# A change to a kernel

A Trainium2 kernel in raw Bass. Each change is traced through the code before it is run; then its result is given, and at the end why.

## The inputs

The reference program's inputs, by name, type and shape:

~~~text
L0_attn_x: float32 [8, 256, 256]
L0_attn_w_qkv: float32 [768, 256]
L0_attn_w_lr: float32 [6, 256]
L0_attn_w_o: float32 [256, 256]
L0_attn_w0: float32 [2, 128, 128]
L0_attn_w1: float32 [2, 128, 128]
L0_attn_w2: float32 [2, 128, 128]
L0_attn_o_norm_w: float32 [128]
L0_ffn_gate_w: float32 [16, 256]
L0_ffn_w13: float32 [16, 352, 256]
L0_ffn_w2: float32 [16, 256, 176]
L0_ffn_sw13: float32 [704, 256]
L0_ffn_sw2: float32 [256, 352]
L0_c: float32 [8, 256]
L0_wmod: float32 [256, 1536]
~~~

## The kernel

This version passes the check below. Parts that the changes do not touch are left out, as marked.

~~~python
import math
import struct
from contextlib import ExitStack
import concourse.bass as bass
from concourse import mybir
F32 = mybir.dt.float32
F32R = mybir.dt.float32r
BF16 = mybir.dt.bfloat16
ALU = mybir.AluOpType
ACT = mybir.ActivationFunctionType
AX = mybir.AxisListType
P = 128
B, L, D = 8, 256, 256
T = B * L
NT = T // P
TPB = L // P
BLK = 512
NBLK = T // BLK
KC = D // P
NH, HD = 2, 128
QKV = 3 * D
NLR = 3 * NH
NMAT = B * NH * 3
# ... lines 24 to 29 left out
CPG = 5
# ... lines 31 to 34 left out
LN_EPS = 1e-5
L2_EPS = 1e-5
BASE_LR = 0.01
BASE_LR_INV = BASE_LR + math.log(-math.expm1(-BASE_LR))
NS_COEFFS = [(4.0848, -6.8946, 2.927), (3.9505, -6.3029, 2.6377), (3.7418, -5.5913, 2.3037),
             (2.8769, -3.1427, 1.2046), (2.8366, -3.0525, 1.2012)]
NS_STEPS = len(NS_COEFFS)
SA, CA, GA, SB_, CB, GB = range(6)
# ... lines 43 to 47 left out
NS = [tuple(as_bf16(v) for v in abc) for abc in NS_COEFFS]
def build(nc, x_d, c_d, wmod_d, qkvw_d, w02_d, w1_d, wnat_d, wo_d, onw_d, gate_d, sel_d, ident_d, moew_d, out_d):
    ctx = ExitStack()
    with ctx:
# ... lines 52 to 61 left out
        def sb(name, shape, dt):
            n = 1
            for s in shape[1:]:
                n *= s
            return at(name, shape, dt, region(n * (2 if dt == BF16 else 4)))
        K16 = T * 2 * 4
# ... lines 68 to 71 left out
        R_qT = region(K16)
        R_kT = region(K16)
        R_vT = region(K16)
        R_dw = region(NMAT * P * 4)
        R_x1T = R_kT + NMAT * P * 4
        R_tmp = region(32768)
# ... lines 78 to 80 left out
        qk = at("qk", [P, 2 * NH, NT, P], F32, R_q)
        v = at("v", [P, NH, NT, P], F32, R_v)
        qT = at("qT", [P, NH, T], F32, R_qT)
        kT = at("kT", [P, NH, T], F32, R_kT)
        vT = at("vT", [P, NH, T], F32, R_vT)
        h1T = at("h1T", [P, KC, T], F32, R_dw)
        dw = at("dw", [P, NMAT, P], F32, R_dw)
        X = at("X", [P, NMAT, P], BF16, R_q)
        WT = at("WT", [P, NMAT, P], F32, R_kT)
        h2T = at("h2T", [P, KC, T], F32, R_qT)
        x1T = at("x1T", [P, KC, T], F32, R_x1T)
        h2hi = at("h2hi", [P, KC, T], F32R, R_x1T + K16)
        assert R_x1T + 2 * K16 == R_dw + NMAT * P * 4
        h2lo = at("h2lo", [P, KC, T], F32R, R_q)
        wog = at("wog", [P, B, NH, D], F32, R_wo)
        whi = [at("whi0", [P, CPG, WCOLS], F32R, R_k), at("whi1", [P, CPG, WCOLS], F32R, R_wo)]
        wlo = [at("wlo0", [P, CPG, WCOLS], F32R, R_v), at("wlo1", [P, CPG, WCOLS], F32R, R_x)]
        def carve(start, names):
            made, where = [], start
            for name, shape, dt in names:
                n = 2 if dt == BF16 else 4
                for s in shape[1:]:
                    n *= s
# ... lines 104 to 117 stand in the diff
        s_sb, hid, dhb, dgb, kl0, kl2, vl1 = ([tb[i], tb[7 + i]] for i in range(7))
        sg, u = tb[14], tb[15]
        (XT, Ar, Br), end = carve(R_tmp, [
            ("XT", [P, NMAT, P], BF16), ("Ar", [P, 2, BLK], BF16), ("Br", [P, 2, BLK], BF16)])
        assert end <= R_wo
        (g_sb, gh, osq, oT), end = carve(R_tmp, [
            ("g_sb", [P, 2, NH, L], F32), ("gh", [P, 2, NH, L], F32), ("osq", [P, 2, NH, L], F32), ("oT", [P, 2, NH, L], F32)])
        assert end <= R_tmp + 20480
        (ex, pe, top8, rep, msk, cmb, r1, r2, c3), end = carve(R_tmp, [
# ... lines 127 to 129 left out
        (sgm, am, pm, ahi, alo), end = carve(R_kT, [
            ("sgm", [P, 2, BLK], F32), ("am", [P, 2, BLK], F32), ("pm", [P, 3, BLK], F32)] + [
            ("ahi", [P, 3, BLK], F32R), ("alo", [P, 2, BLK], F32R)])
        assert end <= R_x1T
        (raw,), end = carve(R_tmp + 20480, [("raw", [P, 2, WCOLS], F32)])
        assert end <= R_wo
        ident = sb("ident", [P, P], F32)
        identb = sb("identb", [P, P], BF16)
        aI = sb("aI", [P, NS_STEPS, P], BF16)
# ... lines 139 to 145 left out
        scT = sb("scT", [P, KC, B], F32)
        modc = sb("modc", [P, 6, KC, B], F32)
        gab = sb("gab", [P, KC, B], F32)
        gsg = sb("gsg", [P, KC, B], F32)
        onw = sb("onw", [P, 1], F32)
# ... lines 151 to 161 stand in the diff
        lrs = sb("lrs", [P, NT, NLR], F32)
        lrq = sb("lrq", [P, NT, NLR], F32)
        lrp = sb("lrp", [P, NT, NLR], F32)
        lr = sb("lr", [P, NT, NLR], F32)
        fss = sb("fss", [P, NMAT], F32)
        fnb = sb("fnb", [P, NMAT], BF16)
        finv = sb("finv", [P, NMAT], F32)
# ... lines 169 to 175 stand in the diff
        oss = sb("oss", [P, NT * NH], F32)
        rr = sb("rr", [P, NT * NH], F32)
        mx = sb("mx", [P, NT], F32)
        sm = sb("sm", [P, NT], F32)
        junk = sb("junk", [P, P], F32)
        banks = [ctx.enter_context(nc.psum_tensor(f"ps{i}", [P, 2 * BLK], F32)) for i in range(4)]
# ... lines 182 to 191 stand in the diff
            "f_ps", "f_sd", "f_b", "f_inv", "x_init", "t_ps", "t_sb", "a_ps", "a_sb", "b_ps", "b_sb", "x_ps", "x_sb",
            "w_ok", "wt_ps", "wt_sb", "rss_ok", "ws_chain", "w_scale",
            "gh_ps", "g_ok", "gh_ok", "o_ps", "o_ok", "osq_ok", "oss_ps", "oss_v", "rr_ok", "y_ps", "x1a", "x1_ok",
            "x1t_ps", "x1t_ok", "stat2", "agg2", "var2", "rs2_ok", "xn2_ok", "tr2_ps", "h2_ok", "hi_ok", "lo_ok",
            "lg_ps", "rt", "rt_ex", "c3_ok", "c3_ps", "c3T_ok",
            "w_hi", "w_prep", "e_up", "e_sg", "e_a", "e_p", "e_hi", "e_lo", "e_dn", "y_acc")}
        block = ctx.enter_context(nc.Block())
        def bc(ap, n):
            return ap.to_broadcast(list(ap.shape[:-1]) + [n])
# ... lines 201 to 207 left out
            return bank(4 + i).rearrange("p (m d) -> p m d", d=P)
        def xt_ps(m):
            return bank(6 + m % 2).bitcast(BF16)[:, 0:BLK].rearrange("p (a d) -> p a d", d=P)
        def c3_ps(blk):
            return bank(4 + blk % 2).bitcast(BF16)[0:SPLITS * CROWS, 0:BLK]
# ... lines 213 to 220 stand in the diff
            sp.dma_start(sel[:, :, :], sel_d).then_inc(S["ld_sel"], 16)
            sp.wait_ge(S["dw_ps"], B)
            for j in range(CH):
                if j >= 2:
                    sp.wait_ge(S["w_prep"], j - 1)
                sp.dma_start(raw[:, j % 2, :], moew_d[:, j, :]).then_inc(S[f"ld_raw{j % 2}"], 16)
            for i in range(NBLK):
                sp.wait_ge(S["y_acc"], 2 * KC * ((NWG - 1) * NBLK + i + 1))
                sp.dma_start(out_d[:, :, i * BLK:(i + 1) * BLK], x1T[:, :, i * BLK:(i + 1) * BLK]).then_inc(S["st_out"], 16)
            sp.wait_ge(S["st_out"], 16 * NBLK)
        @block.gpsimd
        def _(po):
# ... lines 233 to 242 stand in the diff
                i, t = b % 2, b * TPB
                if b >= 2:
                    po.wait_ge(S["dw_ps"], b - 1)
                for h in range(NH):
                    for dst, j in ((kl0, 0), (kl2, 2)):
                        out = dst[i][:, :, :].rearrange("p (t h) d -> p t h d", h=NH)[:, :, h, :]
                        po.tensor_tensor(out, qk[:, NH + h, t:t + TPB, :], bc(lr[:, t:t + TPB, 3 * h + j:3 * h + j + 1], P),
                                         ALU.mult).then_inc(S["b_kl"], 1)
                po.wait_ge(S["b_u"], b + 1)
                po.tensor_tensor(u[:, :, :], s_sb[i][:, :, :], u[:, :, :], ALU.subtract).then_inc(S["b_ds"], 1)
            def split_weights(j):
                wg, c = divmod(j, CPG)
                if c == 0:
                    if wg == 0:
                        po.wait_ge(S["x_init"], NGRP)
                        po.wait_ge(S["dw_ps"], B)
                    elif wg == 1:
                        po.wait_ge(S["y_ps"], NT)
                        po.wait_ge(S["tr2_ps"], B)
                    else:
                        po.wait_ge(S["e_dn"], (wg - 1) * NBLK * CPG)
                po.wait_ge(S[f"ld_raw{j % 2}"], 16 * (j // 2 + 1))
                po.tensor_copy(whi[wg % 2][:, c, :], raw[:, j % 2, :]).then_inc(S["w_hi"], 1)
                po.wait_ge(S["w_hi"], j + 1)
                po.tensor_tensor(wlo[wg % 2][:, c, :], raw[:, j % 2, :], whi[wg % 2][:, c, :].bitcast(F32),
                                 ALU.subtract).then_inc(S["w_prep"], 1)
            for j in range(CPG):
                split_weights(j)
            for g in range(NGRP):
                po.wait_ge(S["x_sb"], NGRP * (NS_STEPS - 1) + g + 1)
                wv = dw[:, g * MPG:(g + 1) * MPG, :]
                po.tensor_tensor(wv, wv, X[:, g * MPG:(g + 1) * MPG, :], ALU.add).then_inc(S["w_ok"], 1)
# ... lines 275 to 289 stand in the diff
                b = s - 1
                if b >= 0:
                    po.wait_ge(S["oss_v"], b + 1)
                    po.tensor_tensor(rr[:, 4 * b:4 * b + 4], oss[:, 4 * b:4 * b + 4], mhalf[:, :], ALU.pow).then_inc(S["rr_ok"], 1)
                if s + 2 < B:
                    row_scales(s + 2)
                if b >= 0:
                    t = TPB * b
                    po.wait_ge(S["var2"], b + 1)
                    po.tensor_tensor(rstd[:, t:t + TPB], var2[:, t:t + TPB], mhalf[:, 0:TPB], ALU.pow).then_inc(S["rs2_ok"], 1)
            for j in range(CPG, CH):
# ... lines 301 to 345 stand in the diff
                    m = b * 6 + h * 3
                    if h == 0:
                        ac.wait_ge(S["dw_ps"], b + 1)
                    ac.activation(dw[:, m:m + 3, :], bank(6 + h)[:, 0:3 * P].rearrange("p (a d) -> p a d", d=P),
                                  ACT.Copy).then_inc(S["dw_sb"], 1)
            def grad_squares(b):
                ac.wait_ge(S["xb_ok"], b + 1)
                for m in range(b * 6, b * 6 + 6):
                    if m:
                        ac.wait_ge(S["f_ss"], m)
                    ac.activation(junk[:, :], X[:, m, :], ACT.Square, bias=zero[:, :], accum_out=fss[:, m:m + 1]).then_inc(S["f_ss"], 1)
            for b in range(B):
# ... lines 358 to 361 left out
                ac.activation(s_sb[i][:, :, :], gate_ps(i), ACT.Sigmoid, bias=zero[:, :]).then_inc(S["sig"], 1)
# ... lines 363 to 376 left out
            ac.activation(fnb[:, :], bank(0)[:, 0:NMAT], ACT.Sqrt, bias=zero[:, :]).then_inc(S["f_sd"], 1)
            for g in range(NGRP):
                ac.wait_ge(S["t_ps"], g + 1)
                ac.activation(XT[:, g * MPG:(g + 1) * MPG, :], xt_ps(g), ACT.Copy).then_inc(S["t_sb"], 1)
            for r in range(NGRP * NS_STEPS + 2):
                n = r
                if n < NGRP * NS_STEPS:
# ... lines 384 to 386 left out
                    ac.activation(Ar[:, n % 2, :], bank(n % 2), ACT.Copy, scale=NS[n // NGRP][1]).then_inc(S["a_sb"], 1)
                n = r - 2
                if n >= 0:
                    g = n % NGRP
                    ac.wait_ge(S["x_ps"], n + 1)
                    ac.activation(X[:, g * MPG:(g + 1) * MPG, :], bank(4 + n % 2).rearrange("p (a d) -> p a d", d=P),
                                  ACT.Copy).then_inc(S["x_sb"], 1)
            def row_squares(b):
                ac.wait_ge(S["w_ok"], (6 * b + 5) // MPG + 1)
                for m in range(6 * b, 6 * b + 6):
                    if m:
                        ac.wait_ge(S["rss_ok"], m)
                    ac.activation(junk[:, :], dw[:, m, :], ACT.Square, bias=zero[:, :], accum_out=rows[:, m:m + 1]).then_inc(S["rss_ok"], 1)
            row_squares(0)
            row_squares(1)
            for s in range(B + 3):
                b = s - 1
                if 0 <= b < B:
# ... lines 405 to 407 left out
                    ac.activation(osq[:, b % 2, :, :], oT[:, b % 2, :, :], ACT.Square, bias=zero[:, :]).then_inc(S["osq_ok"], 1)
                b = s
                if b < B:
                    ac.wait_ge(S["gh_ps"], b + 1)
                    ac.wait_ge(S["w_scale"], b + 1)
                    if b >= 2:
                        ac.wait_ge(S["gh_ok"], NH * (b - 1))
                    for h in range(NH):
                        ac.activation(g_sb[:, b % 2, h, :], bank(2)[:, h * L:(h + 1) * L], ACT.Silu,
                                      scale=wsc[:, b, 3 * h:3 * h + 1], bias=zero[:, :]).then_inc(S["g_ok"], 1)
                b = s - 3
                if b >= 0:
# ... lines 420 to 425 stand in the diff
                    ac.wait_ge(S["h2_ok"], KC * (b + 1))
                    ac.activation(h2hi[:, :, tok], h2T[:, :, tok], ACT.Copy).then_inc(S["hi_ok"], 1)
                for b in (2 * s + 2, 2 * s + 3):
                    if b < B:
                        row_squares(b)
                b = s - 2
                if 0 <= b < B:
                    ac.wait_ge(S["x1t_ps"], b + 1)
                    ac.wait_ge(S["rss_ok"], NMAT)
                    ac.activation(x1T[:, :, b * L:(b + 1) * L], bank(6).rearrange("p (c t) -> p c t", c=KC), ACT.Copy).then_inc(S["x1t_ok"], 1)
            ac.wait_ge(S["rt"], 2)
            ac.activation(ex[:, :, :], ex[:, :, :], ACT.Exp, bias=zero[:, :]).then_inc(S["rt_ex"], 1)
            for blk in range(NBLK):
                ac.wait_ge(S["c3_ps"], blk + 1)
                ac.activation(c3T[:, blk * BLK:(blk + 1) * BLK], c3_ps(blk), ACT.Copy).then_inc(S["c3T_ok"], 1)
            NU = NWG * NBLK * CPG
            def high(n):
# ... lines 443 to 445 left out
                ac.activation(ahi[:, n % 3, :], pm[:, n % 3, :], ACT.Copy).then_inc(S["e_hi"], 1)
            for n in range(NU):
# ... lines 448 to 450 left out
                ac.activation(sgm[:, n % 2, :], bank(n % 2), ACT.Silu, bias=zero[:, :]).then_inc(S["e_sg"], 1)
                if n >= 1:
                    high(n - 1)
            high(NU - 1)
# ... lines 455 to 515 stand in the diff
                pe_.wait_ge(S["b_dg"], b + 1)
                pe_.wait_ge(S["b_kl"], 4 * (b + 1))
                pe_.wait_ge(S["b_vl"], 4 * (b + 1))
                if b >= 1:
                    pe_.wait_ge(S["dw_sb"], NH * b)
                for h in range(NH):
                    for j, (left, right) in enumerate(((dgb, kl0), (vl1, hid), (dhb, kl2))):
                        for tl in range(TPB):
                            last = mm(bank(6 + h)[:, j * P:(j + 1) * P], left[i][:, tl * NH + h, :], right[i][:, tl * NH + h, :],
                                      start=(tl == 0), stop=(tl == TPB - 1))
                last.then_inc(S["dw_ps"], 1)
            for b in range(B):
                i = b % 2
                if b < 2:
                    pe_.wait_ge(S["at_sb_v"], NBLK * NH)
                    pe_.wait_ge(S["at_sb_a"], 2 * NBLK * NH)
# ... lines 532 to 544 left out
            mm(bank(0)[:, 0:NMAT], ones[:, :], fss[:, :], start=True, stop=True).then_inc(S["f_ps"], 1)
# ... lines 546 to 673 left out
            def down(n):
                wg, blk, c = n // (NBLK * CPG), n // CPG % NBLK, n % CPG
# ... lines 676 to 684 left out
            def up(n):
                wg, blk, c = n // (NBLK * CPG), n // CPG % NBLK, n % CPG
# ... lines 687 to 689 left out
                if wg == 0 and c == 0:
                    pe_.wait_ge(S["lo_ok"], BLK // L * (blk + 1))
# ... lines 692 to 700 left out
            def combine(n):
                wg, blk, c = n // (NBLK * CPG), n // CPG % NBLK, n % CPG
                mm(bank(4 + n % 2), sel[:, wg * CPG + c, :], c3T[:, blk * BLK:(blk + 1) * BLK], start=True, stop=True).then_inc(S["e_up"], 1)
# ... lines 704 to 706 left out
            for blk in range(NBLK):
                if blk >= 2:
                    pe_.wait_ge(S["c3T_ok"], blk - 1)
                for i in range(4):
                    last = pe_.transpose(c3_ps(blk)[:, i * P:(i + 1) * P], c3[:, blk * 4 + i, :], identb[:, :])
                last.then_inc(S["c3_ps"], 1)
            pe_.wait_ge(S["c3T_ok"], NBLK)
            pe_.wait_ge(S["ld_sel"], 16)
# ... lines 715 to 722 left out
        def _(ve):
            ve.memset(zero[:, :], 0.0).then_inc(S["const"], 1)
            ve.memset(eps[:, :], LN_EPS).then_inc(S["const"], 1)
            ve.memset(ones[:, :], 1.0).then_inc(S["const"], 1)
# ... lines 727 to 749 stand in the diff
                ve.wait_ge(done, base + 2)
# ... lines 751 to 797 stand in the diff
                nonlocal n_c
                n_c += 1
                ins.then_inc(S["lr_c"], 1)
                ve.wait_ge(S["lr_c"], n_c)
            step(ve.tensor_scalar(lrp[:, :, :], lra[:, :, :], 2.0, None, ALU.add))
            step(ve.reciprocal(lrp[:, :, :], lrp[:, :, :]))
            step(ve.tensor_tensor(lrs[:, :, :], lra[:, :, :], lrp[:, :, :], ALU.mult))
            step(ve.tensor_tensor(lrq[:, :, :], lrs[:, :, :], lrs[:, :, :], ALU.mult))
            step(ve.tensor_scalar(lrp[:, :, :], lrq[:, :, :], 1.0 / 15, None, ALU.mult))
            for k in (13, 11, 9, 7, 5, 3):
                step(ve.scalar_tensor_tensor(out=lrp[:, :, :], in0=lrp[:, :, :], scalar=1.0 / k, in1=lrq[:, :, :], op0=ALU.add, op1=ALU.mult))
# ... lines 809 to 818 stand in the diff
            for b in range(B):
                i = b % 2
                ve.wait_ge(S["sig"], b + 1)
                if b >= 2:
# ... lines 823 to 825 left out
                ve.tensor_tensor(sg[:, :, :], s_sb[i][:, :, :], gate_ps(i), ALU.mult).then_inc(S["b_sg"], 1)
                ve.wait_ge(S["b_sg"], b + 1)
                ve.scalar_tensor_tensor(out=u[:, :, :], in0=s_sb[i][:, :, :], scalar=-1.0, in1=sg[:, :, :], op0=ALU.add, op1=ALU.mult).then_inc(S["b_u"], 1)
                ve.tensor_tensor(hid[i][:, :, :], sg[:, :, :], hid_ps(i), ALU.mult).then_inc(S["b_hid"], 1)
                ve.tensor_tensor(dhb[i][:, :, :], sg[:, :, :], dh_ps(i), ALU.mult).then_inc(S["b_dhb"], 1)
                ve.wait_ge(S["b_ds"], b + 1)
                ve.tensor_tensor(dgb[i][:, :, :], u[:, :, :], hid_ps(i), ALU.mult).then_inc(S["b_t"], 1)
                ve.wait_ge(S["b_t"], b + 1)
                ve.tensor_tensor(dgb[i][:, :, :], dgb[i][:, :, :], dh_ps(i), ALU.mult).then_inc(S["b_dg"], 1)
# ... lines 835 to 838 left out
            ve.tensor_scalar(fnb[:, :], fnb[:, :], 1e-7, None, ALU.add).then_inc(S["f_b"], 1)
            ve.wait_ge(S["f_b"], 1)
            ve.reciprocal(finv[:, :], fnb[:, :]).then_inc(S["f_inv"], 1)
            ve.wait_ge(S["f_inv"], 1)
            for g in range(NGRP):
                Xg = X[:, g * MPG:(g + 1) * MPG, :]
                ve.tensor_tensor(Xg, Xg, bc(finv[:, g * MPG:(g + 1) * MPG].rearrange("p (a o) -> p a o", o=1), P), ALU.mult).then_inc(S["x_init"], 1)
            NR = NGRP * NS_STEPS
            for r in range(NR + 5):
                n = r - 1
                if 0 <= n < NR:
# ... lines 850 to 853 left out
                    ve.scalar_tensor_tensor(out=Br[:, n % 2, :], in0=bank(2 + n % 2), scalar=c_ / (b_ * b_), in1=Ar[:, n % 2, :],
                                            op0=ALU.mult, op1=ALU.add).then_inc(S["b_sb"], 1)
# ... lines 856 to 865 left out
            for s in range(B + 3):
                b = s - 1
                if 0 <= b < B:
# ... lines 869 to 871 left out
                    for h in range(NH):
                        ve.tensor_scalar(oT[:, b % 2, h, :], bank(4)[:, h * L:(h + 1) * L], wsc[:, b, 3 * h + 1:3 * h + 2],
                                         None, ALU.mult).then_inc(S["o_ok"], 1)
                b = s
                if b < B:
                    ve.wait_ge(S["w_scale"], b + 1)
                    if b >= 2:
                        ve.wait_ge(S["o_ps"], b - 1)
                    for h in range(NH):
                        ve.wait_ge(S["g_ok"], NH * b + h + 1)
                        ve.scalar_tensor_tensor(out=gh[:, b % 2, h, :], in0=bank(3)[:, h * L:(h + 1) * L], scalar=wsc[:, b, 3 * h + 2:3 * h + 3],
                                                in1=g_sb[:, b % 2, h, :], op0=ALU.mult, op1=ALU.mult).then_inc(S["gh_ok"], 1)
                b = s - 1
                if 0 <= b < B:
                    cols = slice(4 * b, 4 * b + 4)
                    ve.wait_ge(S["oss_ps"], b + 1)
                    ve.tensor_scalar(oss[:, cols], bank(7)[:, cols], 1.0 / HD, LN_EPS, ALU.mult, ALU.add).then_inc(S["oss_v"], 1)
                b = s - 2
                if 0 <= b < B:
                    ve.wait_ge(S["rs2_ok"], b + 1)
                    ve.wait_ge(S["x1t_ps"], b + 1)
                    for t in range(b * TPB, (b + 1) * TPB):
                        ve.tensor_scalar(x[:, t, :], x[:, t, :], mv[:, t, 0:1], rstd[:, t:t + 1], ALU.subtract, ALU.mult).then_inc(S["xn2_ok"], 1)
                b = s - 1
                if 0 <= b < B:
                    ve.wait_ge(S["rr_ok"], b + 1)
                    tiles = range(b * TPB, (b + 1) * TPB)
                    for h, done in enumerate(("x1a", "x1_ok")):
                        for t in tiles:
                            ve.wait_ge(S["y_ps"] if h == 0 else S["x1a"], t + 1)
                            ve.scalar_tensor_tensor(out=x[:, t, :], in0=bank(5 * (t % TPB))[:, h * D:(h + 1) * D], scalar=rr[:, t * NH + h:t * NH + h + 1],
                                                    in1=x[:, t, :], op0=ALU.mult, op1=ALU.add).then_inc(S[done], 1)
                    for t in tiles:
                        ve.wait_ge(S["x1_ok"], t + 1)
                        ve.bn_stats(st[:, t, :], x[:, t, :]).then_inc(S["stat2"], 1)
# ... lines 907 to 910 left out
                    ve.tensor_scalar(var2[:, b * TPB:(b + 1) * TPB], mv[:, b * TPB:(b + 1) * TPB, 1], LN_EPS, None, ALU.add).then_inc(S["var2"], 1)
# ... lines 912 to 959 left out
            def add_y(q):
                blk = q % NBLK
# ... lines 962 to 983 left out
def kernel(**inputs):
# ... lines 985 to 991 left out
    wnat = np.stack([m[h] for h in range(NH) for m in (w0, w1, w2)], 1)
# ... lines 993 to 1027 left out
~~~

## The check

Each version is built for the chip and then run in the instruction-level simulator with its race detector on. The run must end, and the outputs must be finite and agree with the reference within bounds. A version can fail by a data race, a semaphore race, a deadlock, NaN or inf, wrong values, a read of memory that it has not written, or a refusal by the build. The simulator fills memory that was never written with NaN and refuses most reads of bytes that still belong to an earlier tile. The race detector takes semaphore waits and drains, with what follows from them, as order. Queue order serves between TensorE's matmuls and transposes, except in the row-tile case below; on another engine it does not order a compute instruction's write after an earlier compute instruction's read, whatever the distance. It also counts as data races, when nothing orders them, two engines on one PSUM bank and 32-partition quadrant, reads included; two matmuls from different row tiles of one tiling mode into one bank and quadrant; and two Pool instructions in which different Q7 cores both read or both write the same 16 partitions, the cores being counted from each operand's start partition. A wait on an engine's compute instruction covers its earlier compute instructions. Most reads of SBUF or PSUM bytes last written under another tensor's name are refused, padding included.

## Change 1, to the kernel above

~~~diff
--- before.py
+++ after.py
@@ -104,14 +104,12 @@
                 made.append(at(name, shape, dt, where))
                 where += (n + 31) // 32 * 32
             return made, where
-        (wmod, xn, sq, ohot, garow, gaab, gasg), end = carve(R_tmp, [
+        (wmod, xn, sq, ohot, garow, gaab, gasg, woT, wnat), end = carve(R_tmp, [
             ("wmod", [P, KC, 6 * D], F32), ("xn", [P, 4, D], F32), ("sq", [P, 2, BLK], F32), ("ohot", [B, B, P], F32),
-            ("garow", [B, D], F32), ("gaab", [B, D], F32), ("gasg", [B, D], F32)])
+            ("garow", [B, D], F32), ("gaab", [B, D], F32), ("gasg", [B, D], F32), ("woT", [P, NH, D], F32), ("wnat", [P, 6, P], F32)])
         assert end <= R_wo
-        (qkvw,), end = carve(R_qT, [("qkvw", [P, KC, QKV + NLR], F32)])
-        assert end <= R_kT
-        (woT, wnat), end = carve(end, [("woT", [P, NH, D], F32), ("wnat", [P, 6, P], F32)])
-        assert end <= R_kT
+        (qkvw,), end = carve(R_dw + K16, [("qkvw", [P, KC, QKV + NLR], F32)])
+        assert end <= R_tmp
         names = [(f"{n}{i}", [P, 4, P], F32) for i in range(2) for n in ("s_", "hid", "dhb", "dgb", "kl0", "kl2", "vl1")]
         tb, end = carve(R_tmp, names + [("sg", [P, 4, P], F32), ("u", [P, 4, P], F32)])
         assert end <= R_wo
@@ -151,11 +149,13 @@
         eps = sb("eps", [P, 1], F32)
         zero = sb("zero", [P, 1], F32)
         wss = sb("wss", [P, 6], F32)
+        wnorm = sb("wnorm", [P, 6], F32)
         st = sb("st", [P, NT, 6], F32)
         mv = sb("mv", [P, NT, 2], F32)
         rstd = sb("rstd", [P, NT], F32)
         var2 = sb("var2", [P, NT], F32)
         ss = sb("ss", [P, 2 * NH, NT], F32)
+        qkn = sb("qkn", [P, 2 * NH, NT], F32)
         rn = sb("rn", [P, 2 * NH, NT], F32)
         lrz = sb("lrz", [P, NT, NLR], F32)
         lra = sb("lra", [P, NT, NLR], F32)
@@ -169,7 +169,7 @@
         rows = sb("rows", [P, NMAT], F32)
         rowsn = sb("rowsn", [P, NMAT], F32)
         rowsi = sb("rowsi", [P, NMAT], F32)
-        half = sb("half", [P, 6], F32)
+        half = sb("half", [P, 16], F32)
         mhalf = sb("mhalf", [P, 4], F32)
         mone = sb("mone", [P, 6], F32)
         wsc = sb("wsc", [P, B, 6], F32)
@@ -182,10 +182,10 @@
         def bank(i):
             return banks[i // 2][:, (i % 2) * BLK:(i % 2 + 1) * BLK]
         S = {n: sem(n) for n in (
-            "ld_x0", "ld_x1", "ld_mod", "ld_qkv", "ld_c", "ld_wn", "ld_w", "ld_sel", "ld_raw0", "ld_raw1", "st_out",
-            "const", "silu_c", "mod_ps", "mod_sb", "mod_ok", "ohot_ok", "ga_ps", "ga_sb", "ga_ok", "gb_ps", "gb_done", "wn_ss",
-            "stat1", "stat", "sd", "rs_ok", "xn_ok", "tr_ps", "h1_ok",
-            "qkv_ps", "qk_sb", "v_sb", "sq_ok", "ss_ok", "nrm", "nrm_ok", "sc_k", "sc_q", "at_ps", "at_sb_a", "at_sb_v",
+            "ld_xa", "ld_xb", "ld_xc", "ld_mod", "ld_mod2", "ld_id", "ld_qkv", "ld_c", "ld_wn", "ld_w", "ld_sel", "ld_raw0", "ld_raw1", "st_out",
+            "const", "silu_c", "mod_ps", "mod_sb", "mod_ok", "ohot_ok", "ga_ps", "ga_sb", "ga_ok", "wo_ok", "gb_ps", "gb_done", "wn_ss", "wn_ok",
+            "stat1", "agg1", "var1", "rs_ok", "xn_ok", "tr_ps", "h1_ok",
+            "qkv_ps", "qk_sb", "v_sb", "sq_ok", "ss_ok", "nrm", "nrm_e", "nrm_ok", "sc_k", "sc_q", "at_ps", "at_sb_a", "at_sb_v",
             "lr_z", "lr_e", "lr_c", "lr_ok",
             "up_ps", "sig", "b_sg", "b_u", "b_ds", "b_dhb", "b_hid", "b_t", "b_dg", "b_kl", "b_vl", "dw_ps", "dw_sb",
             "xb_ok", "f_ss",
@@ -213,8 +213,9 @@
         @block.sync
         def _(sp):
             sp.dma_start(cT[:, :, :], c_d).then_inc(S["ld_c"], 16)
-            sp.dma_start(wmod[:, :, :], wmod_d).then_inc(S["ld_mod"], 16)
-            sp.dma_start(x[:, NT // 2:, :], x_d[:, NT // 2:, :]).then_inc(S["ld_x1"], 16)
+            sp.dma_start(x[:, 0:4, :], x_d[:, 0:4, :]).then_inc(S["ld_xa"], 16)
+            sp.dma_start(x[:, 4:8, :], x_d[:, 4:8, :]).then_inc(S["ld_xb"], 16)
+            sp.dma_start(x[:, 8:, :], x_d[:, 8:, :]).then_inc(S["ld_xc"], 16)
             sp.dma_start(w02[:, :, :], w02_d).then_inc(S["ld_w"], 16)
             sp.dma_start(w1s[:, :, :], w1_d).then_inc(S["ld_w"], 16)
             sp.dma_start(gatew[:, :, :], gate_d).then_inc(S["ld_w"], 16)
@@ -233,10 +234,24 @@
             po.dma_start(wnat[:, :, :], wnat_d).then_inc(S["ld_wn"], 16)
             po.dma_start(woT[:, :, :], wo_d).then_inc(S["ld_wn"], 16)
             po.dma_start(onw[:, :], onw_d).then_inc(S["ld_wn"], 16)
-            po.wait_ge(S["nrm_ok"], 1)
-            for t in range(NT):
-                q_t = qk[:, 0:NH, t, :]
-                po.tensor_tensor(q_t, q_t, bc(rn[:, 0:NH, t:t + 1], P), ALU.mult).then_inc(S["sc_q"], 1)
+            po.wait_ge(S["const"], 6)
+            def inverse_deviation(blk):
+                po.wait_ge(S["var1"], blk + 1)
+                po.tensor_tensor(rstd[:, blk * 4:blk * 4 + 4], var2[:, blk * 4:blk * 4 + 4], mhalf[:, :], ALU.pow).then_inc(S["rs_ok"], 1)
+            for blk in range(NBLK - 1):
+                inverse_deviation(blk)
+            po.wait_ge(S["wn_ss"], 6)
+            po.tensor_tensor(wnorm[:, :], wss[:, :], half[:, 0:6], ALU.pow).then_inc(S["wn_ok"], 1)
+            for blk in range(NBLK):
+                tiles = slice(blk * 4, blk * 4 + 4)
+                po.wait_ge(S["ss_ok"], 4 * (blk + 1))
+                po.tensor_tensor(qkn[:, :, tiles], ss[:, :, tiles], half[:, :].rearrange("p (a t) -> p a t", a=2 * NH), ALU.pow).then_inc(S["nrm"], 1)
+                po.wait_ge(S["nrm_ok"], blk + 1)
+                for t in range(blk * 4, blk * 4 + 4):
+                    q_t = qk[:, 0:NH, t, :]
+                    po.tensor_tensor(q_t, q_t, bc(rn[:, 0:NH, t:t + 1], P), ALU.mult).then_inc(S["sc_q"], 1)
+                if blk == 0:
+                    inverse_deviation(NBLK - 1)
             po.wait_ge(S["lr_ok"], 1)
             po.wait_ge(S["sc_k"], NT)
             for b in range(B):
@@ -275,15 +290,14 @@
             def row_scales(b):
                 m = slice(6 * b, 6 * b + 6)
                 po.wait_ge(S["rss_ok"], 6 * (b + 1))
-                po.tensor_tensor(rowsn[:, m], rows[:, m], half[:, :], ALU.pow).then_inc(S["ws_chain"], 1)
+                po.tensor_tensor(rowsn[:, m], rows[:, m], half[:, 0:6], ALU.pow).then_inc(S["ws_chain"], 1)
                 po.wait_ge(S["ws_chain"], 3 * b + 1)
                 po.tensor_scalar(rowsi[:, m], rowsn[:, m], L2_EPS, None, ALU.add).then_inc(S["ws_chain"], 1)
                 po.wait_ge(S["ws_chain"], 3 * b + 2)
                 po.tensor_tensor(rowsn[:, m], rowsi[:, m], mone[:, :], ALU.pow).then_inc(S["ws_chain"], 1)
                 po.wait_ge(S["ws_chain"], 3 * b + 3)
-                po.tensor_tensor(wsc[:, b, :], rowsn[:, m], wss[:, :], ALU.mult).then_inc(S["w_scale"], 1)
-            po.wait_ge(S["const"], 6)
-            po.wait_ge(S["wn_ss"], 7)
+                po.tensor_tensor(wsc[:, b, :], rowsn[:, m], wnorm[:, :], ALU.mult).then_inc(S["w_scale"], 1)
+            po.wait_ge(S["wn_ok"], 1)
             row_scales(0)
             row_scales(1)
             for s in range(B + 1):
@@ -301,45 +315,50 @@
                 split_weights(j)
         @block.scalar
         def _(ac):
-            ac.dma_start(x[:, 0:NT // 2, :], x_d[:, 0:NT // 2, :]).then_inc(S["ld_x0"], 16)
-            ac.dma_start(ident[:, :], ident_d).then_inc(S["ld_qkv"], 16)
+            ac.dma_start(wmod[:, :, 0:2 * D], wmod_d[:, :, 0:2 * D]).then_inc(S["ld_mod"], 16)
+            ac.dma_start(ident[:, :], ident_d).then_inc(S["ld_id"], 16)
             ac.dma_start(qkvw[:, :, :], qkvw_d).then_inc(S["ld_qkv"], 16)
+            ac.dma_start(wmod[:, :, 2 * D:], wmod_d[:, :, 2 * D:]).then_inc(S["ld_mod2"], 16)
             ac.wait_ge(S["const"], 3)
             ac.wait_ge(S["ld_c"], 16)
             ac.activation(scT[:, :, :], cT[:, :, :], ACT.Silu, bias=zero[:, :]).then_inc(S["silu_c"], 1)
-            ac.wait_ge(S["ld_wn"], 48)
-            for m in range(6):
-                if m:
-                    ac.wait_ge(S["wn_ss"], m)
-                ac.activation(junk[:, :], wnat[:, m, :], ACT.Square, bias=zero[:, :], accum_out=wss[:, m:m + 1]).then_inc(S["wn_ss"], 1)
-            ac.wait_ge(S["wn_ss"], 6)
-            ac.activation(wss[:, :], wss[:, :], ACT.Sqrt, bias=zero[:, :]).then_inc(S["wn_ss"], 1)
-            ac.wait_ge(S["stat"], NT)
-            ac.activation(rstd[:, :], mv[:, :, 1], ACT.Sqrt, bias=eps[:, :]).then_inc(S["sd"], 1)
-            ac.wait_ge(S["mod_ok"], 1)
-            for n in range(NBLK * KC):
-                blk, c = divmod(n, KC)
+            def h1_out(blk, c):
+                n = blk * KC + c
                 ac.wait_ge(S["tr_ps"], n + 1)
                 for i in range(BLK // L):
                     b = blk * (BLK // L) + i
-                    ac.activation(h1T[:, c, b * L:(b + 1) * L], bank(n % 4)[:, i * L:(i + 1) * L], ACT.Identity,
+                    ac.activation(h1T[:, c, b * L:(b + 1) * L], bank(n % 2)[:, i * L:(i + 1) * L], ACT.Identity,
                                   scale=modc[:, CA, c, b:b + 1], bias=modc[:, SA, c, b:b + 1]).then_inc(S["h1_ok"], 1)
-            for t in range(NT):
-                ac.wait_ge(S["qkv_ps"], t + 1)
-                ac.activation(qk[:, :, t, :], bank(4 + t % 2).rearrange("p (a d) -> p a d", d=P), ACT.Silu,
-                              bias=zero[:, :]).then_inc(S["qk_sb"], 1)
-                ac.activation(v[:, :, t, :], bank(6 + t % 2)[:, 0:NH * HD].rearrange("p (a d) -> p a d", d=P), ACT.Silu,
-                              bias=zero[:, :]).then_inc(S["v_sb"], 1)
-                ac.activation(lrz[:, t, :], bank(6 + t % 2)[:, NH * HD:NH * HD + NLR], ACT.Copy).then_inc(S["v_sb"], 1)
-            ac.wait_ge(S["ss_ok"], NT)
-            ac.activation(rn[:, :, :], ss[:, :, :], ACT.Sqrt, bias=zero[:, :]).then_inc(S["nrm"], 1)
+            def turned_out(blk, kind):
+                for h in range(NH):
+                    n = blk * 6 + kind * NH + h
+                    ac.wait_ge(S["at_ps"], n + 1)
+                    dst = (vT, kT)[kind]
+                    ac.activation(dst[:, h, blk * BLK:(blk + 1) * BLK], bank(2 + n % 2), ACT.Copy).then_inc(S["at_sb_a"], 1)
+            ac.wait_ge(S["mod_ok"], 1)
+            for c in range(KC):
+                h1_out(0, c)
+            for t in range(NT + 5):
+                blk, i = divmod(t, 4)
+                if t < NT:
+                    ac.wait_ge(S["qkv_ps"], t + 1)
+                    ac.activation(qk[:, :, t, :], bank(4 + t % 2).rearrange("p (a d) -> p a d", d=P), ACT.Silu,
+                                  bias=zero[:, :]).then_inc(S["qk_sb"], 1)
+                    ac.activation(v[:, :, t, :], bank(6 + t % 2)[:, 0:NH * HD].rearrange("p (a d) -> p a d", d=P), ACT.Silu,
+                                  bias=zero[:, :]).then_inc(S["v_sb"], 1)
+                    ac.activation(lrz[:, t, :], bank(6 + t % 2)[:, NH * HD:NH * HD + NLR], ACT.Copy).then_inc(S["v_sb"], 1)
+                if i in (1, 2) and blk + 1 < NBLK:
+                    h1_out(blk + 1, i - 1)
+                if i in (2, 3) and blk >= 1:
+                    turned_out(blk - 1, i - 2)
+                if t == 3:
+                    ac.wait_ge(S["ld_wn"], 48)
+                    for m in range(6):
+                        if m:
+                            ac.wait_ge(S["wn_ss"], m)
+                        ac.activation(junk[:, :], wnat[:, m, :], ACT.Square, bias=zero[:, :], accum_out=wss[:, m:m + 1]).then_inc(S["wn_ss"], 1)
             ac.wait_ge(S["lr_z"], 2)
             ac.activation(lra[:, :, :], lra[:, :, :], ACT.Exp, scale=-1.0, bias=zero[:, :]).then_inc(S["lr_e"], 1)
-            for n in range(2 * NBLK * NH):
-                kind, blk, h = n // (NBLK * NH), n // NH % NBLK, n % NH
-                ac.wait_ge(S["at_ps"], n + 1)
-                dst = vT if kind == 0 else kT
-                ac.activation(dst[:, h, blk * BLK:(blk + 1) * BLK], bank(n % 4), ACT.Copy).then_inc(S["at_sb_a"], 1)
             ac.wait_ge(S["lr_ok"], 1)
             def grads_out(b):
                 for h in range(NH):
@@ -420,6 +439,7 @@
                     tok = slice(b * L, (b + 1) * L)
                     ac.wait_ge(S["tr2_ps"], b + 1)
                     ac.wait_ge(S["wt_ps"], NGRP)
+                    ac.wait_ge(S["mod_sb"], 8)
                     for c in range(KC):
                         ac.activation(h2T[:, c, tok], bank(1)[:, c * L:(c + 1) * L], ACT.Identity,
                                       scale=modc[:, CB, c, b:b + 1], bias=modc[:, SB_, c, b:b + 1]).then_inc(S["h2_ok"], 1)
@@ -455,61 +475,80 @@
         @block.tensor
         def _(pe_):
             mm = pe_.matmul
-            pe_.wait_ge(S["silu_c"], 1)
-            pe_.wait_ge(S["ld_mod"], 16)
-            for j in range(6):
-                for c in range(KC):
-                    for kc in range(KC):
-                        last = mm(bank(4)[:, (j * KC + c) * B:(j * KC + c + 1) * B],
-                                  wmod[:, kc, j * D + c * P:j * D + (c + 1) * P], scT[:, kc, :], start=(kc == 0), stop=(kc == KC - 1))
-            last.then_inc(S["mod_ps"], 1)
-            for kc in range(KC):
-                last = mm(bank(5)[0:B, 0:D], scT[:, kc, :], wmod[:, kc, GA * D:(GA + 1) * D], start=(kc == 0), stop=(kc == KC - 1))
-            last.then_inc(S["ga_ps"], 1)
-            pe_.wait_ge(S["ld_qkv"], 32)
-            for n in range(NBLK * KC):
-                blk, c = divmod(n, KC)
+            def modulation(js):
+                for j in js:
+                    for c in range(KC):
+                        for kc in range(KC):
+                            last = mm(bank(3)[:, (j * KC + c) * B:(j * KC + c + 1) * B],
+                                      wmod[:, kc, j * D + c * P:j * D + (c + 1) * P], scT[:, kc, :], start=(kc == 0), stop=(kc == KC - 1))
+                last.then_inc(S["mod_ps"], 1)
+            def xn_turned(blk, c):
+                n = blk * KC + c
                 pe_.wait_ge(S["xn_ok"], 4 * (blk + 1))
-                if n >= 4:
-                    pe_.wait_ge(S["h1_ok"], 2 * (n - 3))
+                if n >= 2:
+                    pe_.wait_ge(S["h1_ok"], 2 * (n - 1))
                 for i in range(4):
-                    last = pe_.transpose(bank(n % 4)[:, i * P:(i + 1) * P], xn[:, i, c * P:(c + 1) * P], ident[:, :])
+                    last = pe_.transpose(bank(n % 2)[:, i * P:(i + 1) * P], xn[:, i, c * P:(c + 1) * P], ident[:, :])
                 last.then_inc(S["tr_ps"], 1)
-            pe_.wait_ge(S["ga_ok"], 4)
-            pe_.wait_ge(S["ohot_ok"], 1)
-            for b in range(B):
+            def gate_spread(b):
+                pe_.wait_ge(S["ga_ok"], 4)
+                pe_.wait_ge(S["ohot_ok"], 1)
                 if b < 2:
-                    pe_.wait_ge(S["mod_sb"], 1)
+                    pe_.wait_ge(S["mod_sb"], 3)
                 else:
                     pe_.wait_ge(S["gb_done"], b - 1)
-                mm(bank(4 + b % 2)[:, 0:D], ohot[:, b, :], garow[:, :], start=True, stop=True).then_inc(S["gb_ps"], 1)
-            for t in range(NT):
-                if t < 2:
-                    pe_.wait_ge(S["gb_done"], B)
-                else:
-                    pe_.wait_ge(S["v_sb"], 2 * (t - 1))
-                pe_.wait_ge(S["h1_ok"], 4 * (t // 4 + 1))
-                for o, n0, n1 in ((bank(4 + t % 2), 0, BLK), (bank(6 + t % 2), BLK, QKV + NLR)):
-                    for c in range(KC):
-                        last = mm(o[:, 0:n1 - n0], h1T[:, c, t * P:(t + 1) * P], qkvw[:, c, n0:n1], start=(c == 0), stop=(c == KC - 1))
-                last.then_inc(S["qkv_ps"], 1)
-            for n in range(3 * NBLK * NH):
-                kind, blk, h = n // (NBLK * NH), n // NH % NBLK, n % NH
+                mm(bank(2 + b % 2)[:, 0:D], ohot[:, b, :], garow[:, :], start=True, stop=True).then_inc(S["gb_ps"], 1)
+            def turned(blk, kind):
                 if kind == 0:
                     pe_.wait_ge(S["v_sb"], 2 * 4 * (blk + 1))
                 else:
                     pe_.wait_ge(S["sc_k"] if kind == 1 else S["sc_q"], 4 * (blk + 1))
-                if n < 4:
-                    pe_.wait_ge(S["h1_ok"], 2 * NBLK * KC)
-                elif n - 4 < 2 * NBLK * NH:
-                    pe_.wait_ge(S["at_sb_a"], n - 3)
-                else:
-                    pe_.wait_ge(S["at_sb_v"], n - 3 - 2 * NBLK * NH)
-                for i in range(4):
-                    t = blk * 4 + i
-                    src = v[:, h, t, :] if kind == 0 else qk[:, (NH if kind == 1 else 0) + h, t, :]
-                    last = pe_.transpose(bank(n % 4)[:, i * P:(i + 1) * P], src, ident[:, :])
-                last.then_inc(S["at_ps"], 1)
+                for h in range(NH):
+                    n = blk * 6 + kind * NH + h
+                    if kind == 0 and blk == 0:
+                        pe_.wait_ge(S["gb_done"], B)
+                    elif kind == 0:
+                        pe_.wait_ge(S["at_sb_v"], NH * (blk - 1) + h + 1)
+                    else:
+                        pe_.wait_ge(S["at_sb_a"], 2 * NH * blk + NH * (kind - 1) + h + 1)
+                    for i in range(4):
+                        t = blk * 4 + i
+                        src = v[:, h, t, :] if kind == 0 else qk[:, (NH if kind == 1 else 0) + h, t, :]
+                        last = pe_.transpose(bank(2 + n % 2)[:, i * P:(i + 1) * P], src, ident[:, :])
+                    last.then_inc(S["at_ps"], 1)
+            pe_.wait_ge(S["silu_c"], 1)
+            pe_.wait_ge(S["ld_mod"], 16)
+            modulation((SA, CA))
+            pe_.wait_ge(S["ld_id"], 16)
+            for c in range(KC):
+                xn_turned(0, c)
+            pe_.wait_ge(S["ld_qkv"], 16)
+            for t in range(NT + 5):
+                blk, i = divmod(t, 4)
+                if t < NT:
+                    if t >= 2:
+                        pe_.wait_ge(S["v_sb"], 2 * (t - 1))
+                    pe_.wait_ge(S["h1_ok"], 4 * (blk + 1))
+                    for o, n0, n1 in ((bank(4 + t % 2), 0, BLK), (bank(6 + t % 2), BLK, QKV + NLR)):
+                        for c in range(KC):
+                            last = mm(o[:, 0:n1 - n0], h1T[:, c, t * P:(t + 1) * P], qkvw[:, c, n0:n1], start=(c == 0), stop=(c == KC - 1))
+                    last.then_inc(S["qkv_ps"], 1)
+                if t == 0:
+                    pe_.wait_ge(S["ld_mod2"], 16)
+                    pe_.wait_ge(S["mod_sb"], 1)
+                    modulation((SB_, CB, GB))
+                    for kc in range(KC):
+                        last = mm(bank(2)[0:B, 0:D], scT[:, kc, :], wmod[:, kc, GA * D:(GA + 1) * D], start=(kc == 0), stop=(kc == KC - 1))
+                    last.then_inc(S["ga_ps"], 1)
+                if 2 <= t < 6:
+                    gate_spread(2 * (t - 2))
+                    gate_spread(2 * (t - 2) + 1)
+                if i in (1, 2) and blk + 1 < NBLK:
+                    xn_turned(blk + 1, i - 1)
+                if i in (2, 3) and blk >= 1:
+                    turned(blk - 1, i - 2)
+                if i == 0 and blk >= 2:
+                    turned(blk - 2, 2)
             pe_.wait_ge(S["ld_w"], 48)
             def grads(b):
                 i = b % 2
@@ -727,23 +766,20 @@
             ve.memset(half[:, :], 0.5).then_inc(S["const"], 1)
             ve.memset(mhalf[:, :], -0.5).then_inc(S["const"], 1)
             ve.memset(mone[:, :], -1.0).then_inc(S["const"], 1)
-            ve.wait_ge(S["ld_qkv"], 32)
-            ve.tensor_copy(identb[:, :], ident[:, :]).then_inc(S["const"], 1)
-            for k in range(NS_STEPS):
-                ve.tensor_scalar(aI[:, k, :], ident[:, :], NS[k][0], None, ALU.mult).then_inc(S["const"], 1)
-            ve.tensor_copy(ohot[:, :, :], bc(ident[0:B, 0:B].rearrange("p (b o) -> p b o", o=1), P)).then_inc(S["ohot_ok"], 1)
-            for t in range(NT):
-                if t % 8 == 0:
-                    ve.wait_ge(S["ld_x0" if t == 0 else "ld_x1"], 16)
-                ve.bn_stats(st[:, t, :], x[:, t, :]).then_inc(S["stat1"], 1)
-            for t in range(NT):
-                ve.wait_ge(S["stat1"], t + 1)
-                ve.bn_aggr(mv[:, t, :], st[:, t, :]).then_inc(S["stat"], 1)
-            ve.wait_ge(S["mod_ps"], 1)
-            ve.tensor_copy(modc[:, :, :, :], bank(4)[:, 0:6 * KC * B].rearrange("p (j c b) -> p j c b", j=6, c=KC)).then_inc(S["mod_sb"], 1)
-            ve.wait_ge(S["mod_sb"], 1)
-            for j in (CA, CB):
-                ve.tensor_scalar(modc[:, j, :, :], modc[:, j, :, :], 1.0, None, ALU.add).then_inc(S["mod_sb"], 1)
+            def stats(blk):
+                for t in range(blk * 4, blk * 4 + 4):
+                    ve.bn_stats(st[:, t, :], x[:, t, :]).then_inc(S["stat1"], 1)
+                for t in range(blk * 4, blk * 4 + 4):
+                    ve.wait_ge(S["stat1"], t + 1)
+                    ve.bn_aggr(mv[:, t, :], st[:, t, :]).then_inc(S["agg1"], 1)
+                ve.wait_ge(S["agg1"], 4 * (blk + 1))
+                ve.tensor_scalar(var2[:, blk * 4:blk * 4 + 4], mv[:, blk * 4:blk * 4 + 4, 1], LN_EPS, None, ALU.add).then_inc(S["var1"], 1)
+            def normalise(blk):
+                ve.wait_ge(S["rs_ok"], blk + 1)
+                if blk >= 1:
+                    ve.wait_ge(S["tr_ps"], KC * blk)
+                for t in range(blk * 4, blk * 4 + 4):
+                    ve.tensor_scalar(xn[:, t % 4, :], x[:, t, :], mv[:, t, 0:1], rstd[:, t:t + 1], ALU.subtract, ALU.mult).then_inc(S["xn_ok"], 1)
             def gate_of(dst, src, mag, sign, done, base):
                 ve.scalar_tensor_tensor(out=mag, in0=src, scalar=-1.0, in1=src, op0=ALU.mult, op1=ALU.max).then_inc(done, 1)
                 ve.tensor_scalar(sign, src, 0.0, 2.0, ALU.is_ge, ALU.mult).then_inc(done, 1)
@@ -751,47 +787,84 @@
                 ve.tensor_scalar(mag, mag, 0.25, None, ALU.max).then_inc(done, 1)
                 ve.wait_ge(done, base + 3)
                 ve.scalar_tensor_tensor(out=dst, in0=sign, scalar=-1.0, in1=mag, op0=ALU.add, op1=ALU.mult).then_inc(done, 1)
-            gate_of(modc[:, GB, :, :], modc[:, GB, :, :], gab[:, :, :], gsg[:, :, :], S["mod_sb"], 3)
-            ve.wait_ge(S["mod_sb"], 7)
-            ve.tensor_copy(gab[:, :, :], modc[:, GB, :, :]).then_inc(S["mod_ok"], 1)
-            ve.wait_ge(S["sd"], 1)
-            ve.reciprocal(rstd[:, :], rstd[:, :]).then_inc(S["rs_ok"], 1)
-            ve.wait_ge(S["rs_ok"], 1)
-            for t in range(NT):
-                if t >= 4:
-                    ve.wait_ge(S["tr_ps"], KC * (t // 4))
-                ve.tensor_scalar(xn[:, t % 4, :], x[:, t, :], mv[:, t, 0:1], rstd[:, t:t + 1], ALU.subtract, ALU.mult).then_inc(S["xn_ok"], 1)
-            ve.wait_ge(S["ga_ps"], 1)
-            ve.tensor_copy(garow[:, :], bank(5)[0:B, 0:D]).then_inc(S["ga_sb"], 1)
-            ve.wait_ge(S["ga_sb"], 1)
-            gate_of(garow[:, :], garow[:, :], gaab[:, :], gasg[:, :], S["ga_ok"], 0)
-            ve.wait_ge(S["ld_wn"], 48)
-            ve.tensor_scalar(woT[:, :, :], woT[:, :, :], onw[:, 0:1], None, ALU.mult).then_inc(S["ga_sb"], 1)
-            ve.wait_ge(S["ga_sb"], 2)
-            for b in range(B):
+            def gate_rows(b):
                 ve.wait_ge(S["gb_ps"], b + 1)
                 for h in range(NH):
-                    last = ve.tensor_tensor(wog[:, b, h, :], bank(4 + b % 2)[:, 0:D], woT[:, h, :], ALU.mult)
+                    last = ve.tensor_tensor(wog[:, b, h, :], bank(2 + b % 2)[:, 0:D], woT[:, h, :], ALU.mult)
                 last.then_inc(S["gb_done"], 1)
+            def q_out(blk):
+                for h in range(NH):
+                    n = blk * 6 + 2 * NH + h
+                    ve.wait_ge(S["at_ps"], n + 1)
+                    ve.tensor_copy(qT[:, h, blk * BLK:(blk + 1) * BLK], bank(2 + n % 2)).then_inc(S["at_sb_v"], 1)
+            def scale_k(blk):
+                tiles = slice(blk * 4, blk * 4 + 4)
+                ve.wait_ge(S["nrm"], blk + 1)
+                ve.tensor_scalar(qkn[:, :, tiles], qkn[:, :, tiles], L2_EPS, None, ALU.add).then_inc(S["nrm_e"], 1)
+                ve.wait_ge(S["nrm_e"], blk + 1)
+                ve.reciprocal(rn[:, :, tiles], qkn[:, :, tiles]).then_inc(S["nrm_ok"], 1)
+                ve.wait_ge(S["nrm_ok"], blk + 1)
+                for t in range(blk * 4, blk * 4 + 4):
+                    k_t = qk[:, NH:2 * NH, t, :]
+                    ve.tensor_tensor(k_t, k_t, bc(rn[:, NH:2 * NH, t:t + 1], P), ALU.mult).then_inc(S["sc_k"], 1)
+            ve.wait_ge(S["ld_xa"], 16)
+            stats(0)
+            ve.wait_ge(S["mod_ps"], 1)
+            psum_mod = bank(3)[:, 0:6 * KC * B].rearrange("p (j c b) -> p j c b", j=6, c=KC)
+            ve.tensor_copy(modc[:, SA:CA + 1, :, :], psum_mod[:, SA:CA + 1, :, :]).then_inc(S["mod_sb"], 1)
+            ve.wait_ge(S["mod_sb"], 1)
+            ve.tensor_scalar(modc[:, CA, :, :], modc[:, CA, :, :], 1.0, None, ALU.add).then_inc(S["mod_ok"], 1)
+            normalise(0)
+            ve.wait_ge(S["ld_xb"], 16)
+            stats(1)
+            normalise(1)
+            ve.wait_ge(S["ld_xc"], 16)
+            stats(2)
             for t in range(NT):
+                blk, i = divmod(t, 4)
                 ve.wait_ge(S["qk_sb"], t + 1)
                 if t >= 2:
                     ve.wait_ge(S["ss_ok"], t - 1)
                 ve.tensor_tensor(sq[:, t % 2, :].rearrange("p (a d) -> p a d", d=P), qk[:, :, t, :], qk[:, :, t, :], ALU.mult).then_inc(S["sq_ok"], 1)
                 ve.wait_ge(S["sq_ok"], t + 1)
                 ve.tensor_reduce(ss[:, :, t], sq[:, t % 2, :].rearrange("p (a d) -> p a d", d=P), AX.X, ALU.add).then_inc(S["ss_ok"], 1)
+                if t == 0:
+                    ve.wait_ge(S["ld_id"], 16)
+                    ve.tensor_copy(ohot[:, :, :], bc(ident[0:B, 0:B].rearrange("p (b o) -> p b o", o=1), P)).then_inc(S["ohot_ok"], 1)
+                    ve.wait_ge(S["mod_ps"], 2)
+                    ve.tensor_copy(modc[:, SB_:GB + 1, :, :], psum_mod[:, SB_:GB + 1, :, :]).then_inc(S["mod_sb"], 1)
+                    ve.wait_ge(S["ga_ps"], 1)
+                    ve.tensor_copy(garow[:, :], bank(2)[0:B, 0:D]).then_inc(S["ga_sb"], 1)
+                    ve.wait_ge(S["mod_sb"], 2)
+                    ve.tensor_scalar(modc[:, CB, :, :], modc[:, CB, :, :], 1.0, None, ALU.add).then_inc(S["mod_sb"], 1)
+                    gate_of(modc[:, GB, :, :], modc[:, GB, :, :], gab[:, :, :], gsg[:, :, :], S["mod_sb"], 3)
+                    ve.wait_ge(S["ga_sb"], 1)
+                    gate_of(garow[:, :], garow[:, :], gaab[:, :], gasg[:, :], S["ga_ok"], 0)
+                if t == 1:
+                    ve.wait_ge(S["ld_wn"], 48)
+                    ve.tensor_scalar(woT[:, :, :], woT[:, :, :], onw[:, 0:1], None, ALU.mult).then_inc(S["wo_ok"], 1)
+                    ve.wait_ge(S["wo_ok"], 1)
+                if 2 <= t < 6:
+                    gate_rows(2 * (t - 2))
+                    gate_rows(2 * (t - 2) + 1)
+                if t == 6:
+                    stats(3)
+                if i == 3 and 1 <= blk + 1 < NBLK - 1:
+                    normalise(blk + 2)
+                if i == 0 and blk >= 1:
+                    scale_k(blk - 1)
+                if i == 0 and blk >= 2:
+                    q_out(blk - 2)
+                if t == 9:
+                    ve.tensor_copy(identb[:, :], ident[:, :]).then_inc(S["const"], 1)
+                    for k in range(NS_STEPS):
+                        ve.tensor_scalar(aI[:, k, :], ident[:, :], NS[k][0], None, ALU.mult).then_inc(S["const"], 1)
             ve.wait_ge(S["v_sb"], 2 * NT)
             ve.tensor_scalar(lrz[:, :, :], lrz[:, :, :], BASE_LR_INV, None, ALU.add).then_inc(S["lr_z"], 1)
             ve.wait_ge(S["lr_z"], 1)
             ve.scalar_tensor_tensor(out=lra[:, :, :], in0=lrz[:, :, :], scalar=-1.0, in1=lrz[:, :, :], op0=ALU.mult, op1=ALU.max).then_inc(S["lr_z"], 1)
-            ve.wait_ge(S["nrm"], 1)
-            ve.tensor_scalar(rn[:, :, :], rn[:, :, :], L2_EPS, None, ALU.add).then_inc(S["nrm"], 1)
-            ve.wait_ge(S["nrm"], 2)
-            ve.reciprocal(rn[:, :, :], rn[:, :, :]).then_inc(S["nrm_ok"], 1)
-            ve.wait_ge(S["nrm_ok"], 1)
-            for t in range(NT):
-                k_t = qk[:, NH:2 * NH, t, :]
-                ve.tensor_tensor(k_t, k_t, bc(rn[:, NH:2 * NH, t:t + 1], P), ALU.mult).then_inc(S["sc_k"], 1)
+            scale_k(NBLK - 1)
+            q_out(NBLK - 2)
             ve.wait_ge(S["lr_e"], 1)
             n_c = 0
             def step(ins):
@@ -809,10 +882,7 @@
             step(ve.scalar_tensor_tensor(out=lrp[:, :, :], in0=lrp[:, :, :], scalar=1.0, in1=lrs[:, :, :], op0=ALU.add, op1=ALU.mult))
             step(ve.tensor_scalar(lrz[:, :, :], lrz[:, :, :], 0.0, None, ALU.max))
             ve.scalar_tensor_tensor(out=lr[:, :, :], in0=lrp[:, :, :], scalar=2.0, in1=lrz[:, :, :], op0=ALU.mult, op1=ALU.add).then_inc(S["lr_ok"], 1)
-            for n in range(NBLK * NH):
-                blk, h = divmod(n, NH)
-                ve.wait_ge(S["at_ps"], 2 * NBLK * NH + n + 1)
-                ve.tensor_copy(qT[:, h, blk * BLK:(blk + 1) * BLK], bank(n % 4)).then_inc(S["at_sb_v"], 1)
+            q_out(NBLK - 1)
             def cast_grads(b):
                 ve.wait_ge(S["dw_sb"], NH * (b + 1))
                 ve.tensor_copy(X[:, b * 6:b * 6 + 6, :], dw[:, b * 6:b * 6 + 6, :]).then_inc(S["xb_ok"], 1)
~~~

### Trace

1. The hunks in order.
   - Carve: `woT` and `wnat` move into `R_tmp`, and `qkvw` moves to `R_dw + K16`.
   - New tiles are `wnorm` and `qkn`. `half` grows to 16 columns.
   - The semaphore list gains `ld_xa/xb/xc`, `ld_mod2`, `ld_id`, `wo_ok`, `wn_ok`, `agg1`, `var1` and `nrm_e`.
   - The sync queue loads `x` in three pieces.
   - Pool takes the pow work for `rstd`, `wnorm` and `qkn`, and scales q per block. `row_scales` reads `wnorm`.
   - Scalar splits the `wmod` load and interleaves `h1_out`, the qkv copies, `turned_out` and the wnat squares.
   - Scalar also gains `ac.wait_ge(S["mod_sb"], 8)` before the `h2T` writes.
   - Tensor is pipelined: banks 0-1 for `xn_turned`, 2-3 for modulation, gate rows and `turned`, 4-7 for qkv.
   - Vector is pipelined. The modulation copy is done in two halves, and the copy of `modc` GB into `gab` goes.

2. Space. `R_tmp` holds `wmod` 12288, `xn` 4096, `sq` 4096, `ohot` 4096, three rows of 1024, `woT` 2048 and `wnat` 3072. The total is 32768, exactly `region(32768)`. `qkvw` takes 2*774*4 = 6192, padded to 6208, and 16384 + 6208 = 22592 is within the 24576 of `R_dw`. `h1T` ends at 16384, so the two do not meet. The space closes.

3. Does the gradient phase overwrite the moved tiles too early? `sg` (28672) and `u` (30720) cover `wnat` and part of `woT`. Vector writes them after `sig`, which Scalar raises after its wnat squares. The `woT` reads end in `gb_done`, which Tensor awaits in `turned(0, 0)`, and Vector later waits on `at_ps`. Pool's `kl0`/`kl2` cover `wmod`, `ohot`, `garow` and `gaab`, and come after `lr_ok`, which follows all of those readers. `dw` covers `qkvw` only after `dw_ps`, from a later Tensor instruction. This closes.

4. Start. `modulation((SA, CA))` writes bank 3 columns 0..31 and needs only `wmod[:, :, 0:2 * D]`. Vector copies `psum_mod[:, SA:CA + 1]`, so `mod_sb` = 1. The CA add raises `mod_ok`, on which Scalar waits before `h1_out`. At t=0 Tensor waits `mod_sb` 1 before it writes bank 3 again, so there is no bank meeting. A `first_mm` clears bits and not data, by the Trainium skill's PSUM page, and the first half is already out anyway.

5. Pool's order: can it block? `inverse_deviation(0..2)` needs `var1` 3, that is `stats(2)`, after `normalise(1)`, which needs `tr_ps` 2. Tensor gives both with no `h1_ok` wait (n < 2). Then `wn_ss` 6 comes from Scalar at t=3, which needs `qkv_ps` 4. Tensor's gates up to t=3 need Vector at t=2, and `gate_rows` there needs `gb_ps` 1 and 2, raised by Tensor at t=2. `scale_k(0)` at Vector t=4 needs `nrm` 1, from `ss_ok` 4. `var1` 4 comes at Vector t=6, and `normalise(3)` at t=7 needs `rs_ok` 4, after Pool's first block of q. No cycle.

6. Banks 2-3 in `turned`. Blk 0 kind 0 waits `gb_done` 8; kind 1 waits `at_sb_a` 4*blk + h + 1, the copy of n-2; kind 2 waits 4*blk + 2 + h + 1. Blk 1 kind 0 (n=6, 7) waits `at_sb_v` 1, 2, the copies of n=4, 5. The last trips are t=18, 19, 20, for block 3 kinds 0, 1, 2. Totals are `at_sb_a` 16 and `at_sb_v` 8, which match the waits `2 * NBLK * NH` and `NBLK * NH`. For qkv, `v_sb` 2*(t-1) is tile t-2's copies. `xn_turned` at n=2 waits `h1_ok` 2, the copies of n=0. All right.

7. Gate rows. `gate_spread(0)` reuses bank 2 after `ga_ok` 4, which follows the `garow` copy. `gate_spread(1)` reuses bank 3 after `mod_sb` 3, which follows the second copy. Later rows wait `gb_done` b-1.

8. New Pool operands: `half` viewed as [P, 4, 4] matches `ss[:, :, tiles]`, all SBUF, and `const` 6 covers the memsets. `wnorm` is written once, and `wn_ok` 1 precedes `row_scales`. Q scaling waits `nrm_ok`, after Vector has squared the tiles.

9. Can `mod_sb` reach 8? The increments, all on Vector:
   - `modc[:, SA:CA + 1, :, :]` copy: 1.
   - `modc[:, SB_:GB + 1, :, :]` copy: 2.
   - `modc[:, CB, :, :]` add: 3.
   - `gate_of(..., S["mod_sb"], 3)`: `mag` 4, `sign` 5, then `ve.wait_ge(done, base + 2)` at 5; the `max` makes 6, then the wait at 6; the final product makes 7.

   The CA add goes to `S["mod_ok"]`, not to `mod_sb`. In the old text the two adds of `for j in (CA, CB)` gave 2 and 3, and `ve.wait_ge(S["mod_sb"], 7)` stood after the gate, so the old total was also 7. The internal waits 5 and 6 fit base 3, so none is missing from the function: both hunks and the line between them print it whole. The other `gate_of` uses `ga_ok`, and no other printed line increments `mod_sb`.

10. Consequence. In Scalar's `for s in range(B + 3)`, `b = s - 3` is first 0 at s=3. There `ac.wait_ge(S["mod_sb"], 8)` sees 7 for ever. `h2_ok` is never raised, so Vector and Tensor work behind it stalls, `lo_ok` does not come for `up`, `y_acc` is not reached, and sync never stores the output.

11. Remaining places. `gab` now keeps the clamped magnitude instead of the gate. Whether a left-out line (`add_y`) reads `gab` is not shown, and it would come after the hang. `junk` passes from the wnat squares to `grad_squares` with no direct wait on Scalar, but `xb_ok` from Vector comes after Scalar's later `dw_sb`, which covers the squares. `identb` and `aI` are made at Vector t=9, after `ld_id`.

12. Weighing. The space, banks and per-block counts hold, and no unordered pair was found before the second stage. The one certain fault is the wait for 8 on a semaphore whose printed increments add up to 7, met on every schedule. The forecast is that Scalar stops at s=3 and the run does not end.

Verdict before the run: it deadlocks (chance of passing: 4 in 100).

### Result

The version deadlocked.

~~~text
DeadlockException: Deadlock detected!
simulate(): machine quiescent with 29 timeline(s) still parked — deadlock:
  core 0 I-1350: parked on SemWait { wait: SyncWait { sync_type: semaphore, id: 117, ant_name: Some("mod_sb"), wait_mode: sem_ge_imm, wait_value: Some(8), wait_reg: None }, receive_overhead_ns: 8 }
  core 0 I-188: parked on SemWait { wait: SyncWait { sync_type: semaphore, id: 216, ant_name: Some("w_prep"), wait_mode: sem_ge_imm, wait_value: Some(6), wait_reg: None }, receive_overhead_ns: 0 }
  core 0 I-440: parked on SemWait { wait: SyncWait { sync_type: semaphore, id: 193, ant_name: Some("oss_v"), wait_mode: sem_ge_imm, wait_value: Some(4), wait_reg: None }, receive_overhead_ns: 35 }
  core 0 I-4434: parked on SemWait { wait: SyncWait { sync_type: semaphore, id: 206, ant_name: Some("h2_ok"), wait_mode: sem_ge_imm, wait_value: Some(2), wait_reg: None }, receive_overhead_ns: 29 }
[cut]
~~~

## Trying a fix

Step 9 found it: `mod_sb` receives 7 increments, while I-1350 is parked on `mod_sb` for 8. The change dropped the wait for 7 and the `gab` copy. Restoring them with a `mod_sb` increment supplies 8; lowering the wait would leave `gab`, likely read in left-out lines, as the magnitude.

~~~diff
--- before.py
+++ after.py
@@ -839,4 +839,6 @@
                     ve.tensor_scalar(modc[:, CB, :, :], modc[:, CB, :, :], 1.0, None, ALU.add).then_inc(S["mod_sb"], 1)
                     gate_of(modc[:, GB, :, :], modc[:, GB, :, :], gab[:, :, :], gsg[:, :, :], S["mod_sb"], 3)
+                    ve.wait_ge(S["mod_sb"], 7)
+                    ve.tensor_copy(gab[:, :, :], modc[:, GB, :, :]).then_inc(S["mod_sb"], 1)
                     ve.wait_ge(S["ga_sb"], 1)
                     gate_of(garow[:, :], garow[:, :], gaab[:, :], gasg[:, :], S["ga_ok"], 0)
~~~

The wait for 7 orders the copy after the last read of `gab` as `mag` and after the write of `modc` GB. The copy makes `mod_sb` 8, so Scalar can pass its wait at s=3. Earlier thresholds and banks do not change, and both operands are in SBUF. The remaining risk is a fault in the second stage, such as one resting on left-out lines, that the deadlock hid; the printed counts show none. Chance of passing: 90 in 100.

The patched version passed the check.

The run confirms that an eighth increment of `mod_sb` ends the deadlock in the simulator; the patched version was not run on a chip. The patch cures the fault and gives up one part of the change, the dropped `gab` copy. That left-out lines read `gab` was a guess, which this run does not test. Waiting for 7 in Scalar would also end this deadlock, but it leaves the magnitude in `gab`, so it is right only if no left-out line reads `gab` as the gate.

## Why change 1 failed

A wait for at least n is met only if the increments that can come before it add up to n; the rule comes from the code and the message. Before the change Scalar needed no such wait: `mod_ok` rose only after `ve.wait_ge(S["mod_sb"], 7)`, and Scalar waited for `mod_ok` before it wrote `h1T`, so all that it reads of `modc` was ready by then. After the change `mod_ok` covers only SA and CA; the value 8 is the fault, not the presence of a wait. A chip would hang as well (not run); the Trainium skill's page on debugging hangs lists unsatisfiable semaphore waits as a usual cause.

The trace in hindsight. Steps 9 and 10 decided it, and they hold. Recounted, `R_tmp` is 32768 bytes, `qkvw` 6208 padded, `at_sb_a` ends at 16 and `at_sb_v` at 8.

Step 11 left open whether left-out lines read `gab`. The patched version puts the gate back into it, so the run leaves that open. The pass also supports the reasoning of steps 2 to 8 on space, banks and order, in the simulator only.

To carry over. When a change splits or reroutes the increments of a semaphore, or adds a wait on it, add up every increment on that semaphore, helper functions included, and compare the total with each wait value.
